# A change to a kernel

A Trainium2 kernel in raw Bass. Each change is traced through the code before it is run; then its result is given, and at the end why.

## The inputs

From the reference program:

~~~python
kernel_name = 'mk_decoder_postln_d1_seqx_r8_f940e2'
~~~

The reference program's inputs, by name, type and shape:

~~~text
x: float32 [16, 128, 256]
fside_S2_0: float32 [128]
ctx_2048: float32 [16, 128, 256]
L0_attn_wq: float32 [256, 256]
L0_attn_wk: float32 [256, 256]
L0_attn_wv: float32 [256, 256]
L0_attn_wo: float32 [256, 256]
L0_attn_fq1_w: float32 [16, 16]
L0_attn_fq1_b: float32 [16]
L0_attn_fq2_w: float32 [16, 16]
L0_attn_fq2_b: float32 [16]
L0_attn_fk1_w: float32 [16, 16]
L0_attn_fk1_b: float32 [16]
L0_attn_fk2_w: float32 [16, 16]
L0_attn_fk2_b: float32 [16]
L0_attn_norm_w: float32 [16]
L0_xattn_k: float32 [16, 256]
L0_ffn_gate_W_packed: int32 [2048, 128]
L0_ffn_gate_scales: float32 [2048, 8]
L0_ffn_up_W_packed: int32 [2048, 128]
L0_ffn_up_scales: float32 [2048, 8]
L0_ffn_down_W_packed: int32 [256, 1024]
L0_ffn_down_scales: float32 [256, 64]
~~~

## The kernel

This version passes the check below. Parts that the changes do not touch are left out, as marked.

~~~python
import concourse.bass as bass
from concourse import mybir
from contextlib import ExitStack
F32 = mybir.dt.float32
F32R = mybir.dt.float32r
I32 = mybir.dt.int32
F16 = mybir.dt.float16
ALU = mybir.AluOpType
ACT = mybir.ActivationFunctionType
AX = mybir.AxisListType
P = 128
B, S, D = 16, 128, 256
H, DK = 16, 16
NB = 4
G = B // NB
T = NB * S
KT = D // P
HT = 8
CH, CI = 16, 8
F = 2048
NT = F // P
# ... lines 22 to 24 left out
NU_S = KT * NB
# ... lines 26 to 28 left out
def count(eng, sem, per_group, g, k):
    value = per_group * g + k
    if isinstance(value, int) and value <= 0:
        return
    eng.wait_ge(sem, value)
def nothing(*_):
    pass
def decoder_layer(nc, x, xT, ctx, ctxT, wq, wk, wvT, woT, fT, bias, skip, toep,
# ... lines 37 to 42 left out
    with ExitStack() as stack:
# ... lines 44 to 54 left out
        ident = sb("ident", [P, P])
        causal = sb("causal", [P, P])
        head_one = sb("head_one", [P, HT, DK])
        skip_mat = sb("skip_mat", [P, CH, CI])
# ... lines 59 to 74 left out
        x_sb = sb("x_sb", [P, NB, D])
        ctxT_sb = sb("ctxT_sb", [P, KT, T])
        res_sb = ctxT_sb[:].rearrange("p k (b t) -> p (k b t)", b=NB).rearrange("p (b f) -> p b f", f=D)
# ... lines 78 to 84 left out
        fac_sb = prod_sb = kT_sb
        v_sb = sb("v_sb", [P, NB, HT, 3 * DK])
        ctx_sb = sb("ctx_sb", [P, NB, D])
# ... lines 88 to 90 left out
        ve = sb("ve", [P, 3, NB])
        st = sb("st", [P, 3, NB, 6])
        mv = sb("mv", [P, 3, NB, 2])
        x2_sb = sb("x2_sb", [P, NB, D])
        qbd = sb("qbd", [P, 4, T])
        q_two = qbd[:].rearrange("p u (k c) -> p u k c", c=S)
        kv_sb = qbd[:, 0:2, :]
        z_sb = qbd[:, 2:4, :]
        front_ps = stack.enter_context(nc.psum_tensor("front_bank", [P, 4, T], F32))
        psum = [None] * 4 + [stack.enter_context(nc.psum_tensor(f"bank{i}", [P, T], F32)) for i in range(4, 8)]
        fb = [front_ps[:, i, :] for i in range(4)]
        def o_part(mt):
            return front_ps[:, :, 256 + mt * S:256 + (mt + 1) * S]
        def factor_part(mt):
            return front_ps[:, :, mt * S:(mt + 1) * S]
        def by_seq(tile, mt):
            return tile[:, mt, :].rearrange("p (b t) -> p b t", t=S)
        gate_ps, up_ps = psum[4], psum[5]
        down_ps = psum[6:8]
        skip_ps = x2T_ps = psum[4:6]
# ... lines 111 to 124 left out
        x2hi_ready, gelu_ready, ihi_ready, whi_ready = sems(
            "x2hi_ready", "gelu_ready", "ihi_ready", "whi_ready")
        dve_const, bd_ready, qk_ready, sm_ready, on_ready, z_ready, conv_ready = sems(
            "dve_const", "bd_ready", "qk_ready", "sm_ready", "on_ready", "z_ready", "conv_ready")
        ms_ready, newton_step, rms_ready, half_ready, sk_ready, x2lo_ready, inter_ready, ilo_ready = sems(
            "ms_ready", "newton_step", "rms_ready", "half_ready", "sk_ready", "x2lo_ready", "inter_ready", "ilo_ready")
        shifted, masked, deq_ready, wlo_ready = sems("shifted", "masked", "deq_ready", "wlo_ready")
        y_ready, st_ready, mv_ready, ve_ready, ln_ready = (
            sems(*[f"{n}{i}" for i in (1, 2, 3)]) for n in ("y_ready", "st_ready", "mv_ready", "ve_ready", "ln_ready"))
# ... lines 134 to 137 left out
        last_mm, last_stored = sems("last_mm", "last_stored")
# ... lines 139 to 144 left out
        x2T_hi = sb("x2T_hi", [P, 2, T], F32R)
        x2T_lo = sb("x2T_lo", [P, 2, T], F32R)
        inter_hi = sb("inter_hi", [P, 2, T], F32R)
        raw_q = ctxT_sb
        raw_k = x1T_sb
        f_bd = gate_q[:].rearrange("p k (b s) -> p (k b) s", s=P)[:, 0:4, :]
        raw_wq = raw_q[:].rearrange("p k (a n) -> p (k a) n", n=D)[:, 0:KT, :]
        raw_wk = raw_k[:].rearrange("p k (a n) -> p (k a) n", n=D)[:, 0:KT, :]
        def channels(tile, kt, h):
            return tile[:, kt, :].rearrange("p (b c) -> p b c", c=S)[:, :, h * CI:(h + 1) * CI]
        def pairs(tile, i):
            return tile[:, i, :].rearrange("p (k b j i) -> p k b j i", k=KT, b=NB, i=CI)
        units = [(m, c) for c in range(NQ) for m in range(3)]
        NU = len(units)
        packed = [(gate_p, gate_s), (up_p, up_s), (down_p, down_s)]
        scores = [("score", u) for u in range(NU_S + 1)]
        conv = [("conv", h) for h in range(CH)]
        slots = [[] for _ in range(NT)]
        for n in range(4):
            slots[n] = scores[2 * n:2 * n + 2]
        pause = ("pause", 0)
        slots[4] = [scores[NU_S], ("squares", 0), ("squares", 1)]
        slots[5] = [("sums", 0), ("sums", 1), ("rms", 0)]
        slots[6] = [pause, pause, ("wide", 0)]
        slots[7] = [("factor", 0), pause, pause]
        slots[8] = [("outproj", 0), ("outproj", 1), pause]
        slots[9] = [("norm", 0), pause, ("x1T", 0)]
# ... lines 172 to 183 stand in the diff
                for _ in range(times):
                    for n in pieces:
                        unpack(n)
                        break
            def run(g, stages):
                for name, k in stages:
# ... lines 190 to 201 stand in the diff
                for stage in slots[s]:
                    run(0, [stage])
                    if with_piece(*stage):
                        beside()
# ... lines 206 to 212 stand in the diff
            turn(G - 2, G - 1, None)
            for s in range(NT):
                slot(G - 1, None, s)
            finish()
        def spread_waits(eng, g, u):
            mt, b = u // NB, u % NB
            count(eng, qk_ready, 4, g, 2 * mt + 1)
            if u >= 4:
                count(eng, s_mm, NU_S, g, u - 3)
            elif u < 2:
                count(eng, y_mm, 16, g, 0)
                count(eng, conv_ready, 16, g, 0)
            return mt, b
        block = stack.enter_context(nc.Block())
        @block.sync
        def _(sp):
            def load_xT(g, tok):
                count(sp, v_mm, 2, g, 0)
                sp.dma_start(xT_sb[:], xT_v[:, :, bass.ds(tok, T)]).then_inc(ld_xT, 16)
            def load(g):
                tok, seq = (g * T, g * NB) if isinstance(g, int) else (sp.snap(g * T), sp.snap(g * NB))
                if not isinstance(g, int) or g:
                    load_xT(g, tok)
                if isinstance(g, int):
                    sp.wait_ge(*((z_ready, 16 * g) if g else (fold_mm, 4)))
# ... lines 238 to 241 left out
                sp.dma_start(x_sb[:], x_v[:, bass.ds(seq, NB), :]).then_inc(ld_x, 16)
                sp.dma_start(ctx_sb[:], ctx_v[:, bass.ds(seq, NB), :]).then_inc(ld_ctx, 16)
# ... lines 244 to 260 left out
            with sp.Fori(2, G) as g:
                load(g)
            for j in range(2):
                sp.wait_ge(res_ready, NB * (G - 1) + 2 * j + 2)
                pair = slice(2 * j, 2 * j + 2)
                at = (G - 1) * NB + 2 * j
                sp.dma_start(out_v[:, at:at + 2, :], res_sb[:, pair]).then_inc(last_stored, 16)
            sp.wait_ge(stored, 16 * (G - 1))
            sp.wait_ge(last_stored, 32)
        @block.gpsimd
        def _(pool):
            nc.gpsimd.memset(ident[:], 0.0).then_inc(filled, 1)
            nc.gpsimd.memset(causal[:], 1.0).then_inc(filled, 1)
            nc.gpsimd.memset(head_one[:], 1.0).then_inc(filled, 1)
            nc.gpsimd.memset(skip_mat[:], 1.0).then_inc(filled, 1)
# ... lines 276 to 278 left out
            masks = ((head_one, HT, DK), (skip_mat, CH, CI))
# ... lines 280 to 286 left out
            nc.gpsimd.affine_select(out=ident[:], in_=ident[:], compare_op=ALU.not_equal, fill=1.0,
# ... lines 288 to 291 left out
            def rstd(g, ln):
                for j in range(2):
                    count(pool, ve_ready[ln], 2, g, j + 1)
                    nc.gpsimd.tensor_tensor(ve[:, ln, 2 * j:2 * j + 2], ve[:, ln, 2 * j:2 * j + 2],
                                            minus_half[:].broadcast_to([P, 2]), ALU.pow).then_inc(rstd_ready[ln], 1)
            def spread(g, u):
                mt, b = spread_waits(pool, g, u)
                nc.gpsimd.tensor_tensor(q_two[:, u % 4, 0:2],
                                        qT_sb[:, mt, b * S:(b + 1) * S].unsqueeze(1).broadcast_to([P, 2, S]),
                                        half_sel[:].unsqueeze(2).broadcast_to([P, 2, S]),
                                        ALU.mult).then_inc(spread_ready[1], 1)
            def score(g, u):
                if u + 2 < NU_S and u % 2:
                    spread(g, u + 2)
            def norm(g, _):
                rstd(g, 0)
            def x1T(g, _):
                products(g, 0)
            def skip_products(g, j):
                count(pool, x1_ready, NB, g, NB)
                count(pool, ld_ctx, 16, g, 16)
                count(pool, s_mm, NU_S, g, NU_S)
                nc.gpsimd.tensor_tensor(prod_sb[:, j, :], x_sb[:, 2 * j:2 * j + 2].rearrange("p b f -> p (b f)"),
                                        ctx_sb[:, 2 * j:2 * j + 2].rearrange("p b f -> p (b f)"), ALU.mult)\
                    .then_inc(prod_ready, 1)
            def conv(g, h):
                if h < CH - 1:
                    products(g, h + 1)
                if h in (CH - 4, CH - 2):
                    skip_products(g, h // 2 + 2 - CH // 2)
            def products(g, h):
                if h == 0:
                    count(pool, ld_ctxT, 16, g, 16)
                    count(pool, s_mm, NU_S, g, NU_S)
                if h >= 2:
                    count(pool, y_mm, 16, g, h - 1)
                for kt in range(KT):
                    if h == 0:
                        count(pool, x1T_ready, 2, g, kt + 1)
                    v_i = channels(x1T_sb, kt, h).unsqueeze(2).broadcast_to([P, NB, CI, CI])
# ... lines 332 to 338 stand in the diff
                        beside(pair)
                    spread(g, 1)
                if done is not None:
                    rstd(done, 2)
# ... lines 343 to 349 stand in the diff
            def split_x(g):
                for kt in range(KT):
                    count(act, ld_xT, 16, g, 16)
                    nc.scalar.activation(xT_hi[:, kt, :], xT_sb[:, kt, :], ACT.Copy)\
                        .then_inc(xhi_ready, 1)
            act.dma_start(f_small[:], fT.rearrange("n p e -> p n e")).then_inc(ld_factors, 16)
            act.dma_start(b_small[:, 0:5], bias).then_inc(ld_small, 16)
            act.dma_start(skip_sb[:], skip).then_inc(ld_small, 16)
            act.dma_start(wv_sb[:], wvT.rearrange("(k p) n -> p k n", p=P)).then_inc(ld_wo, 16)
            act.dma_start(wo_sb[:], woT.rearrange("(k p) n -> p k n", p=P)).then_inc(ld_wo, 16)
            for i in range(4):
                if i == 2:
                    split_x(0)
                act.wait_ge(fold_mm, i + 1)
                nc.scalar.activation(fold_hi[:, i].rearrange("p k n -> p (k n)"), fb[i][:, :], ACT.Copy)\
                    .then_inc(foldhi_ready, 1)
            act.wait_ge(ld_wo, 32)
            nc.scalar.activation(wv_hi[:], wv_sb[:], ACT.Copy).then_inc(wvhi_ready, 1)
            act.wait_ge(filled, 6)
            act.wait_ge(bd_ready, 1)
            def unpack(step):
                n = step - 1
# ... lines 372 to 376 left out
            def proj(g, p):
# ... lines 378 to 382 left out
                nc.scalar.activation(gate_q[:, (p // 2) % 2, :], fb[0][:, :], ACT.Identity,
                                     scale=DK ** -0.5 if is_q else 1.0,
                                     bias=b_small[:, 5:6] if is_q else b_small[:, 3:4]).then_inc(q2_ready, 1)
            def vproj(g, j):
                count(act, v_mm, 2, g, j + 1)
                count(act, o_mm, NU_S, g, 0)
                nc.scalar.activation(
                    v_sb[:, 2 * j:2 * j + 2].rearrange("p b t (w e) -> p (b t) w e", e=DK)[:, :, 0:3:2, :],
                    fb[2 + j][:, :].rearrange("p (n w e) -> p n w e", w=2, e=DK), ACT.Copy).then_inc(v_ready, 1)
            def spread(g, u):
                mt, b = spread_waits(act, g, u)
                for k in range(2):
                    last = nc.scalar.activation(q_two[:, u % 4, k], qT_sb[:, mt, b * S:(b + 1) * S],
                                                ACT.Copy, scale=half_sel[:, k:k + 1])
                last.then_inc(spread_ready[0], 1)
            def score(g, u):
# ... lines 399 to 405 left out
            def wide(g, _):
# ... lines 407 to 411 left out
            def factor(g, _):
# ... lines 413 to 415 left out
            def x1T(g, _):
                for j in range(KT):
                    count(act, x1T_mm, 2, g, j + 1)
                    nc.scalar.activation(x1T_sb[:, j, :], fb[2 + j][:, :], ACT.Copy).then_inc(x1T_ready, 1)
# ... lines 420 to 425 left out
            def conv(g, h):
                if h + NTOEP - 1 < CH:
                    load_filter(g, h + NTOEP - 1)
            def norm(g, _):
                for h in range(NTOEP - 1):
                    load_filter(g, h)
            def turn(done, prev, g, beside=nothing):
                if g is not None:
# ... lines 434 to 440 left out
                if prev is not None:
                    for w in range(2):
                        count(act, x2T_mm, 2, prev, w + 1)
                        nc.scalar.activation(x2T_hi[:, w, :], x2T_ps[w][:, :], ACT.Copy).then_inc(x2hi_ready, 1)
                if g is not None:
                    vproj(g, 1)
            def gelu(g, n):
                count(act, gate_mm, NT, g, n + 1)
                if n >= 2:
                    count(act, down_mm, NT, g, n - 1)
                nc.scalar.activation(inter[:, n % 2, :], gate_ps[:, :], ACT.Gelu_apprx_tanh).then_inc(gelu_ready, 1)
            def inner_hi(g, n):
                count(act, inter_ready, NT, g, n + 1)
                if n >= 2:
                    count(act, down_mm, NT, g, n - 1)
                nc.scalar.activation(inter_hi[:, n % 2, :], inter[:, n % 2, :], ACT.Copy).then_inc(ihi_ready, 1)
            schedule(act, turn, {"score": score, "squares": squares, "wide": wide, "factor": factor, "x1T": x1T,
                                 "norm": norm, "conv": conv},
                     gelu, inner_hi, nothing, unpack, nothing)
        @block.vector
        def _(dve):
            def split_x(g):
                for kt in range(KT):
                    count(dve, xhi_ready, 2, g, kt + 1)
                    nc.vector.tensor_tensor(xT_lo[:, kt, :], xT_sb[:, kt, :],
                                            xT_hi[:, kt, :].bitcast(F32), ALU.subtract).then_inc(xlo_ready, 1)
            dve.wait_ge(ld_factors, 16)
            dve.wait_ge(const_ready, 4)
            for i in range(4):
                nc.vector.tensor_tensor(f_bd[:, i, :].rearrange("p (h e) -> p h e", e=DK), head_one[:],
                                        f_small[:, i, :].unsqueeze(1).broadcast_to([P, HT, DK]), ALU.mult)\
# ... lines 472 to 474 left out
            nc.vector.tensor_reduce(half_sel[:], head_one[:, :, 0].rearrange("p (r k) -> p k r", k=2), AX.X, ALU.add)\
                .then_inc(dve_const, 1)
            nc.vector.tensor_scalar(skip_mat[:], skip_mat[:], skip_sb[:, 0:1], None, ALU.mult).then_inc(dve_const, 1)
            nc.vector.tensor_scalar(b_small[:, 5:6], b_small[:, 1:2], DK ** -0.5, None, ALU.mult).then_inc(bd_ready, 1)
            dve.wait_ge(ld_wo, 32)
            nc.vector.tensor_scalar(wo_sb[:], wo_sb[:], b_small[:, 4:5], None, ALU.mult).then_inc(dve_const, 1)
            for i in range(4):
# ... lines 482 to 484 left out
                nc.vector.tensor_tensor(fold_lo[:, i].rearrange("p k n -> p (k n)"), fb[i][:, :],
                                        fold_hi[:, i].rearrange("p k n -> p (k n)").bitcast(F32), ALU.subtract)\
                    .then_inc(foldlo_ready, 1)
            dve.wait_ge(wvhi_ready, 1)
            nc.vector.tensor_tensor(wv_lo[:], wv_sb[:], wv_hi[:].bitcast(F32), ALU.subtract)\
                .then_inc(wvlo_ready, 1)
            dve.wait_ge(dve_const, 8)
            def unpack(n):
# ... lines 493 to 500 left out
                if 0 <= q < NU:
                    m, c = units[q]
                    dve.wait_ge(whi_ready, q + 1)
                    nc.vector.tensor_tensor(ffn_lo[:, m, :, c * QC:(c + 1) * QC], weight[:, q % 2],
                                            ffn_hi[:, m, :, c * QC:(c + 1) * QC].bitcast(F32), ALU.subtract)\
                        .then_inc(wlo_ready, 1)
                if n < NU:
# ... lines 508 to 512 left out
                    nc.vector.scalar_tensor_tensor(weight[:, n % 2], code_f16, 2.0 ** 14,
                                                   raw_s[:, n % 2].unsqueeze(1).broadcast_to([P, 2, QC]),
                                                   ALU.mult, ALU.mult).then_inc(deq_ready, 1)
            def proj(g, p):
# ... lines 517 to 523 left out
                nc.vector.scalar_tensor_tensor((qT_sb if is_q else kT_sb)[:, mt, :], fb[1][:, :],
                                               b_small[:, 0:1] if is_q else b_small[:, 2:3],
                                               gate_q[:, (p // 2) % 2, :], ALU.add, ALU.mult).then_inc(qk_ready, 1)
            def score(g, u):
# ... lines 528 to 531 left out
                nc.vector.tensor_tensor(sc_sb.rearrange("p (r k) c -> p r k c", k=2),
                                        front_ps[:, :, 0:2 * P].rearrange("p r (k c) -> p r k c", c=P),
                                        causal[:].unsqueeze(1).unsqueeze(1).broadcast_to([P, 4, 2, P]), ALU.mult)\
                    .then_inc(sm_ready, 1)
            def rms(g, _):
# ... lines 537 to 539 left out
                nc.vector.tensor_scalar(mean_sq[:], fb[0][:, 0:NB * H], 1.0 / DK, RMS_EPS, ALU.mult, ALU.add)\
# ... lines 541 to 545 left out
                nc.vector.tensor_scalar(inv_rms[:].bitcast(I32), newton[:].bitcast(I32), -1, 0x5f3759df,
                                        ALU.mult, ALU.add).then_inc(newton_step, 1)
                for i in range(3):
                    count(dve, newton_step, STEPS, g, 3 * i + 2)
                    nc.vector.tensor_tensor(newton[:], inv_rms[:], inv_rms[:], ALU.mult).then_inc(newton_step, 1)
                    count(dve, newton_step, STEPS, g, 3 * i + 3)
                    nc.vector.scalar_tensor_tensor(newton[:], newton[:], -0.5, mean_sq[:], ALU.mult, ALU.mult)\
                        .then_inc(newton_step, 1)
                    count(dve, newton_step, STEPS, g, 3 * i + 4)
                    nc.vector.scalar_tensor_tensor(inv_rms[:], newton[:], 1.5, inv_rms[:], ALU.add, ALU.mult)\
                        .then_inc(rms_ready if i == 2 else newton_step, 1)
            def factor(g, _):
                count(dve, o_mm, NU_S, g, NU_S)
                count(dve, rT_ready, 2, g, 2)
                for mt in range(KT):
                    nc.vector.tensor_tensor(by_seq(o_sb, mt), o_part(mt), by_seq(fac_sb, mt), ALU.mult)\
                        .then_inc(on_ready, 1)
            def stats(g, ln, tile, j):
                for b in (2 * j, 2 * j + 1):
                    if b == 2:
                        count(dve, st_ready[ln], NB, g, 2)
                    nc.vector.bn_stats(st[:, ln, b, :], tile[:, b, :]).then_inc(st_ready[ln], 1)
                if j == 0:
                    return
                for b in (0, 1):
                    nc.vector.bn_aggr(mv[:, ln, b, :], st[:, ln, b, :]).then_inc(mv_ready[ln], 1)
                count(dve, st_ready[ln], NB, g, 4)
                count(dve, mv_ready[ln], NB, g, 2)
                nc.vector.tensor_scalar(ve[:, ln, 0:2], mv[:, ln, 0:2, 1], LN_EPS, None, ALU.add).then_inc(ve_ready[ln], 1)
                for b in (2, 3):
                    nc.vector.bn_aggr(mv[:, ln, b, :], st[:, ln, b, :]).then_inc(mv_ready[ln], 1)
                count(dve, mv_ready[ln], NB, g, NB)
                nc.vector.tensor_scalar(ve[:, ln, 2:4], mv[:, ln, 2:4, 1], LN_EPS, None, ALU.add).then_inc(ve_ready[ln], 1)
            def normalise(g, ln, tile, into):
                for b in range(NB):
                    if b % 2 == 0:
                        count(dve, rstd_ready[ln], 2, g, b // 2 + 1)
                    nc.vector.tensor_scalar(into[:, b, :], tile[:, b, :], mv[:, ln, b, 0:1], ve[:, ln, b:b + 1],
                                            ALU.subtract, ALU.mult).then_inc(ln_ready[ln], 1)
            def outproj(g, j):
                count(dve, wo_mm, 2, g, j + 1)
                count(dve, ld_x, 16, g, 16)
                both = x_sb[:, 2 * j:2 * j + 2].rearrange("p b f -> p (b f)")
                nc.vector.tensor_tensor(both, fb[j][:, :], both, ALU.add).then_inc(y_ready[0], 1)
                count(dve, y_ready[0], 2, g, j + 1)
                stats(g, 0, x_sb, j)
            def norm(g, _):
                normalise(g, 0, x_sb, x_sb)
            def conv(g, h):
                if h:
                    conv_sum(g, h - 1)
            def conv_sum(g, h):
                count(dve, y_mm, 16, g, h + 1)
                count(dve, ld_ctxT, 16, g, 16)
                if h >= 2:
                    count(dve, conv_ready, 16, g, h - 1)
                for lt in range(KT):
                    c_i = channels(ctxT_sb, lt, h).unsqueeze(2).broadcast_to([P, NB, CI, CI])
                    last = nc.vector.tensor_tensor(pairs(z_sb, h % 2)[:, lt],
                                                   fb[h % 2][:, :].rearrange("p (k b j i) -> p k b j i", k=KT, b=NB, i=CI)[:, lt],
                                                   c_i, ALU.mult)
                last.then_inc(z_ready, 1)
# ... lines 608 to 635 stand in the diff
                    if not isinstance(g, int) or g:
                        split_x(g)
                if done is not None:
                    total(done)
                if prev is not None:
                    x2_half(prev, 0)
                    x2_rest(prev, 0)
                if g is not None:
                    proj(g, 1)
                    beside(0)
                if prev is not None:
                    x2_half(prev, 1)
                if g is not None:
                    proj(g, 3)
                    beside(1)
                if prev is not None:
                    x2_rest(prev, 1)
                if g is not None:
                    proj(g, 5)
                    beside(2)
                if prev is not None:
                    if done is not None:
                        count(dve, y_ready[2], 2, done, 2)
                    normalise(prev, 1, x_sb, x2_sb)
                if g is not None:
                    proj(g, 7)
                    beside(3)
                if done is not None:
                    count(dve, y_ready[2], 2, done, 2)
# ... lines 665 to 676 stand in the diff
                    count(dve, down_mm, NT, g, n - 1)
                nc.vector.tensor_tensor(inter_lo[:, n % 2, :], inter[:, n % 2, :], inter_hi[:, n % 2, :].bitcast(F32),
                                        ALU.subtract).then_inc(ilo_ready, 1)
            def inner(g, n):
                count(dve, up_mm, NT, g, n + 1)
                count(dve, gelu_ready, NT, g, n + 1)
                nc.vector.tensor_tensor(inter[:, n % 2, :], up_ps[:, :], inter[:, n % 2, :], ALU.mult).then_inc(inter_ready, 1)
            def finish():
                g = G - 1
                dve.wait_ge(stored, 16 * g)
                for j in range(2):
# ... lines 688 to 694 stand in the diff
                        nc.vector.bn_stats(st[:, 2, b, :], res_sb[:, b, :]).then_inc(st_ready[2], 1)
                for j in range(2):
                    pair = slice(2 * j, 2 * j + 2)
                    dve.wait_ge(st_ready[2], NB * g + 2 * j + 2)
                    for b in (2 * j, 2 * j + 1):
                        nc.vector.bn_aggr(mv[:, 2, b, :], st[:, 2, b, :]).then_inc(mv_ready[2], 1)
                    dve.wait_ge(mv_ready[2], NB * g + 2 * j + 2)
                    nc.vector.tensor_scalar(ve[:, 2, pair], mv[:, 2, pair, 1], LN_EPS, None, ALU.add)\
                        .then_inc(ve_ready[2], 1)
                for b in range(NB):
                    dve.wait_ge(rstd_ready[2], 2 * g + b // 2 + 1)
# ... lines 706 to 712 stand in the diff
            for i in range(4):
                pe.wait_ge(dve_const, i + 1)
                raw = raw_wq if i < 2 else raw_wk
                for kt in range(KT):
                    for mt in range(KT):
                        at = kt * D + mt * P
                        last = nc.tensor.matmul(fb[i][:, at:at + P], raw[:, mt, kt * P:(kt + 1) * P], f_bd[:, i, :],
                                                start=True, stop=True)
                last.then_inc(fold_mm, 1)
            pe.wait_ge(ld_wo, 32)
            pe.wait_ge(dve_const, 8)
            def keep_busy(g, times):
                if isinstance(g, int) and g == 0:
                    for _ in range(times):
                        nc.tensor.matmul(down_ps[1][:, :], fold_hi[:, 0, 0, 0:P], xT_hi[:, 0, :],
                                         start=True, stop=True, skip_group_check=True)
            def split_mm(ps, w_hi, w_lo, x_hi, x_lo, start, stop):
                nc.tensor.matmul(ps, w_hi, x_lo, start=start, stop=False, skip_group_check=True)
                nc.tensor.matmul(ps, w_lo, x_hi, start=False, stop=False, skip_group_check=True)
                return nc.tensor.matmul(ps, w_hi, x_hi, start=False, stop=stop, skip_group_check=True)
            def proj(g, p):
                mt, is_k, first = p // 4, p % 4 // 2, p % 2
                if p == 0:
                    count(pe, z_ready, 16, g, 0)
# ... lines 737 to 744 left out
                for kt in range(KT):
                    if p == 0:
                        count(pe, xlo_ready, 2, g, kt + 1)
                    last = split_mm(fb[first][:, :], fold_hi[:, i, kt, cols], fold_lo[:, i, kt, cols],
                                    xT_hi[:, kt, :], xT_lo[:, kt, :], kt == 0, kt == KT - 1)
                last.then_inc(proj_mm, 1)
            def vproj(g, j):
                if j == 0:
                    count(pe, half_ready, 2, g, 0)
                    if isinstance(g, int) and g == 0:
                        pe.wait_ge(wvlo_ready, 1)
                for b in (2 * j, 2 * j + 1):
                    for kt in range(KT):
                        toks = slice(b * S, (b + 1) * S)
                        last = split_mm(fb[2 + j][:, (b % 2) * D:(b % 2 + 1) * D], xT_hi[:, kt, toks],
                                        xT_lo[:, kt, toks], wv_hi[:, kt, :], wv_lo[:, kt, :],
                                        kt == 0, kt == KT - 1)
                last.then_inc(v_mm, 1)
            def score(g, u):
                if u:
# ... lines 765 to 769 left out
                    for odd in range(2):
                        for pair in range(4):
                            last = nc.tensor.matmul(
                                front_ps[32 * pair:32 * pair + 32, b, 256 + mt * S:256 + (mt + 1) * S],
                                v_sb[:, b, 4 * mt + pair, DK * odd:DK * odd + 2 * DK],
                                sc_sb[:, 2 * pair + odd, :], start=odd == 0, stop=odd == 1)
                    last.then_inc(o_mm, 1)
                if u < NU_S:
# ... lines 778 to 782 left out
                    for r in range(4):
                        rows = slice(32 * r, 32 * r + 32)
                        last = nc.tensor.matmul(front_ps[:, r, 0:2 * P].rearrange("p (k c) -> p k c", c=P),
                                                kT_sb[rows, mt, b * S:(b + 1) * S], q_two[rows, u % 4, 0:2],
                                                start=True, stop=True)
                    last.then_inc(s_mm, 1)
                keep_busy(g, 8 if u < NU_S else 4)
            def sums(g, mt):
                count(pe, sq_ready, 2, g, 2)
                for b in range(NB):
                    at = b * H + mt * HT
                    last = nc.tensor.matmul(fb[0][:, at:at + HT], rms_sb[:, mt, b * S:(b + 1) * S], head_sel[:],
                                            start=True, stop=True)
                last.then_inc(ms_mm, 1)
                if mt == KT - 1:
                    keep_busy(g, 15)
            def factor(g, _):
                count(pe, wide_ready, 1, g, 1)
                wide = rms_sb[:].rearrange("p k t -> p (k t)")
                for mt in range(KT):
                    for b in range(NB):
                        at = b * D + mt * P
                        last = nc.tensor.transpose(front_ps[:, b, mt * S:(mt + 1) * S], wide[:, at:at + P], ident[:])
                    last.then_inc(rT_mm, 1)
                keep_busy(g, 8)
            def outproj(g, j):
                count(pe, on_ready, 2, g, 2)
                for b in (2 * j, 2 * j + 1):
                    for kt in range(KT):
                        last = nc.tensor.matmul(fb[j][:, (b % 2) * D:(b % 2 + 1) * D],
                                                o_sb[:, kt, b * S:(b + 1) * S], wo_sb[:, kt, :],
                                                start=kt == 0, stop=kt == KT - 1)
                last.then_inc(wo_mm, 1)
                if j:
                    keep_busy(g, 10)
            def x1T(g, _):
                for b in range(NB):
                    count(pe, x1_ready, NB, g, b + 1)
                    for j in range(KT):
                        last = nc.tensor.transpose(fb[2 + j][:, b * S:(b + 1) * S], x_sb[:, b, j * P:(j + 1) * P],
                                                   ident[:])
                        if b == NB - 1:
                            last.then_inc(x1T_mm, 1)
                keep_busy(g, 4)
            def conv(g, h):
                count(pe, ld_toep[h % NTOEP], 16 * CH // NTOEP, g, 16 * (h // NTOEP + 1))
                count(pe, kv_ready, 32, g, 2 * h + 1)
                if h >= 2:
                    count(pe, z_ready, 16, g, h - 1)
                n = NB * CI * CI
                diag, off = toep_sb[:, h % NTOEP, 0:P], toep_sb[:, h % NTOEP, P:2 * P]
                kv = kv_sb[:, h % 2, :]
                nc.tensor.matmul(fb[h % 2][:, 0:n], diag, kv[:, 0:n], start=True, stop=True)
# ... lines 836 to 846 stand in the diff
                        for lt in range(KT):
# ... lines 848 to 866 stand in the diff
                    vproj(g, 0)
                if prev is not None:
                    x2T(prev)
                if g is not None:
                    vproj(g, 1)
            def weights_ready(g, n, m):
                if isinstance(g, int) and g == 0 and n % 2 == 0:
                    pe.wait_ge(wlo_ready, 3 * (n // 2) + m)
            def down(g, n, pair_done=None):
                weights_ready(g, n, 3)
                count(pe, ihi_ready, NT, g, n + 1)
                count(pe, ilo_ready, NT, g, n + 1)
                cols = slice(n // 2 * D, (n // 2 + 1) * D)
                for b in range(NB):
                    toks = slice(b * S, (b + 1) * S)
                    last = split_mm(down_ps[b // 2][:, (b % 2) * D:(b % 2 + 1) * D],
                                    inter_hi[:, n % 2, toks], inter_lo[:, n % 2, toks],
                                    ffn_hi[:, 2, n % 2, cols], ffn_lo[:, 2, n % 2, cols],
                                    n == 0 and b % 2 == 0, n == NT - 1)
                    if pair_done is not None and b % 2:
                        last.then_inc(pair_done, 1)
                if pair_done is None:
                    last.then_inc(down_mm, 1)
            def times_x2(g, n, m, ps, free, done):
                weights_ready(g, n, m + 1)
                if n:
                    count(pe, free, NT, g, n)
                cols = slice(n * P, (n + 1) * P)
                for w in range(2):
                    if n == 0 and m == 0:
                        count(pe, x2hi_ready, 2, g, w + 1)
                        count(pe, x2lo_ready, 2, g, w + 1)
                    last = split_mm(ps[:, :], ffn_hi[:, m, w, cols], ffn_lo[:, m, w, cols],
                                    x2T_hi[:, w, :], x2T_lo[:, w, :], w == 0, w == 1)
                last.then_inc(done, 1)
            def gate(g, n):
                times_x2(g, n, 0, gate_ps, gelu_ready, gate_mm)
            def up(g, n):
                times_x2(g, n, 1, up_ps, inter_ready, up_mm)
            def down_before(g, n):
# ... lines 907 to 913 stand in the diff
    from concourse.bass_utils import run_bass_kernel_spmd
    a = {name.removeprefix("L0_"): np.asarray(v) for name, v in inputs.items()}
    heads = HT
    taps = a["xattn_k"]
    padded = np.concatenate([np.zeros((CH, P - 1), taps.dtype), taps], axis=1)
    toep = padded[:, P - 1 + np.arange(2 * P)[None, :] - np.arange(P)[:, None]]
    def by_input(packed):
        t = packed.reshape(NT // 2, P, 2, -1).transpose(3, 0, 2, 1)
        return t.reshape(t.shape[0], -1)
    def down_rows(packed):
        t = packed.T.reshape(NT // 2, -1, D).transpose(1, 0, 2)
        return t.reshape(t.shape[0], -1)
    arrays = {
        "x": a["x"],
        "xT": a["x"].transpose(2, 0, 1).reshape(D, B * S),
        "ctx": a["ctx_2048"],
        "ctxT": a["ctx_2048"].transpose(2, 0, 1).reshape(D, B * S),
        "wq": a["attn_wq"],
        "wk": a["attn_wk"],
        "wvT": a["attn_wv"].T,
        "woT": a["attn_wo"].T,
        "fT": np.stack([np.tile(a[f"attn_{n}_w"].T, (heads, 1)) for n in ("fq1", "fq2", "fk1", "fk2")]),
# ... lines 936 to 950 left out
    out = nc.dram_tensor("out_0", (B, S, D), F32, kind="ExternalOutput").ap()
# ... lines 952 to 954 left out
~~~

## The check

Each version is built for the chip and then run in the instruction-level simulator with its race detector on. The run must end, and the outputs must be finite and agree with the reference within bounds. A version can fail by a data race, a semaphore race, a deadlock, NaN or inf, wrong values, a read of memory that it has not written, or a refusal by the build. The simulator fills memory that was never written with NaN and refuses most reads of bytes that still belong to an earlier tile.

## Change 1, to the kernel above

~~~diff
--- before.py
+++ after.py
@@ -172,12 +172,31 @@
         slots[10] = [pause, pause, conv[0]]
         for n in range(5):
             slots[11 + n] = conv[3 * n + 1:3 * n + 4]
+        last_slots = [[] for _ in range(NT)]
+        last_slots[0], last_slots[1], last_slots[2] = scores[0:2], scores[2:5], scores[5:8]
+        for n in range(4, 11):
+            last_slots[n - 1] = slots[n]
+        for n in range(3):
+            last_slots[10 + n] = conv[5 * n + 1:5 * n + 6]
+        join = [("join", k) for k in range(6)]
+        last_slots[13], last_slots[14], last_slots[15] = join[0:3], join[3:6], [("norm2", 0)]
+        def stages(g, s, third):
+            now = (last_slots if g == G - 1 else slots)[s]
+            cut = (0, 1, 2, 2) if len(now) == 2 else [-(-len(now) // 3) if i == 1 and len(now) < 4 else i * len(now) // 3
+                                                      for i in range(4)]
+            return now[cut[third]:cut[third + 1]]
         def with_piece(name, k):
             return name in ("rms", "wide", "factor", "norm") or name == "score" and k < NU_S
         SECOND = [(0, 1, 0) if 3 <= s <= 9 else (0, 0, 0) for s in range(NT)]
         START = 1
         FIRST = START + 4 + sum(with_piece(*stage) for slot in slots for stage in slot)
         UNITS_FIRST = FIRST + 2
+        def is_last(g):
+            return g == G - 1
+        def x2_of(g):
+            return x_sb if is_last(g) else x2_sb
+        def skip_bank(g, j):
+            return fb[j] if is_last(g) else skip_ps[j]
         def schedule(eng, turn, front, gate, up, down, unpack, finish):
             pieces = iter(range(NU + 2))
             def beside(times=1):
@@ -190,12 +209,11 @@
                     if name in front:
                         front[name](g, k)
             def slot(prev, g, s, times=(0, 0, 0)):
-                each = -(-len(slots[s]) // 3)
                 for i, part in enumerate((gate, up, down)):
                     beside(times[i])
                     part(prev, s)
                     if g is not None:
-                        run(g, slots[s][i * each:(i + 1) * each])
+                        run(g, stages(g, s, i))
             beside(START)
             turn(None, None, 0, lambda pair: beside(1))
             for s in range(NT):
@@ -206,7 +224,7 @@
             turn(None, 0, 1, lambda pair: beside(pair // 2))
             for s in range(NT):
                 slot(0, 1, s, SECOND[s])
-            with eng.Fori(2, G) as g:
+            for g in range(2, G):
                 turn(g - 2, g - 1, g)
                 for s in range(NT):
                     slot(g - 1, g, s)
@@ -332,7 +350,7 @@
                     c_j = channels(ctxT_sb, kt, h).unsqueeze(3).broadcast_to([P, NB, CI, CI])
                     nc.gpsimd.tensor_tensor(pairs(kv_sb, h % 2)[:, kt], v_i, c_j, ALU.mult).then_inc(kv_ready, 1)
             def turn(done, prev, g, beside=nothing):
-                if prev is not None:
+                if prev is not None and not is_last(prev):
                     rstd(prev, 1)
                 if g is not None:
                     for pair in range(4):
@@ -343,7 +361,9 @@
                     at = done * NB if isinstance(done, int) else pool.snap(done * NB)
                     count(pool, res_ready, NB, done, NB)
                     pool.dma_start(out_v[:, bass.ds(at, NB), :], res_sb).then_inc(stored, 16)
-            schedule(pool, turn, {"score": score, "norm": norm, "x1T": x1T, "conv": conv}, nothing, nothing, nothing, nothing,
+            def norm2(g, _):
+                rstd(g, 1)
+            schedule(pool, turn, {"score": score, "norm": norm, "norm2": norm2, "x1T": x1T, "conv": conv}, nothing, nothing, nothing, nothing,
                      lambda: rstd(G - 1, 2))
         @block.scalar
         def _(act):
@@ -608,28 +628,56 @@
                 count(dve, z_ready, 16, g, h + 1)
                 nc.vector.tensor_reduce(conv_sb[:, :, :, h * CI:(h + 1) * CI], pairs(z_sb, h % 2), AX.X, ALU.add)\
                     .then_inc(conv_ready, 1)
-            def x2_half(g, j):
-                both = x_sb[:, 2 * j:2 * j + 2].rearrange("p b f -> p (b f)")
-                ctx2 = ctx_sb[:, 2 * j:2 * j + 2].rearrange("p b f -> p (b f)")
+            def pair_of(tile, j):
+                return tile[:, 2 * j:2 * j + 2].rearrange("p b f -> p (b f)")
+            def gated_skip(g, j):
                 count(dve, skip_mm, 2, g, j + 1)
-                nc.vector.tensor_tensor(ctx2, skip_ps[j][:, :], ctx2, ALU.mult).then_inc(sk_ready, 1)
+                nc.vector.tensor_tensor(pair_of(ctx_sb, j), skip_bank(g, j)[:, :], pair_of(ctx_sb, j), ALU.mult)\
+                    .then_inc(sk_ready, 1)
+            def add_conv(g, j):
                 count(dve, cT_mm, 2, g, j + 1)
-                nc.vector.tensor_tensor(both, fb[2 + j][:, :], both, ALU.add).then_inc(half_ready, 1)
-            def x2_rest(g, j):
-                both = x_sb[:, 2 * j:2 * j + 2].rearrange("p b f -> p (b f)")
-                ctx2 = ctx_sb[:, 2 * j:2 * j + 2].rearrange("p b f -> p (b f)")
+                nc.vector.tensor_tensor(pair_of(x_sb, j), fb[2 + j][:, :], pair_of(x_sb, j), ALU.add)\
+                    .then_inc(half_ready, 1)
+            def add_skip(g, j):
                 count(dve, half_ready, 2, g, j + 1)
                 count(dve, sk_ready, 2, g, j + 1)
-                nc.vector.tensor_tensor(both, both, ctx2, ALU.add).then_inc(y_ready[1], 1)
+                nc.vector.tensor_tensor(pair_of(x_sb, j), pair_of(x_sb, j), pair_of(ctx_sb, j), ALU.add)\
+                    .then_inc(y_ready[1], 1)
+            def x2_half(g, j):
+                gated_skip(g, j)
+                add_conv(g, j)
+            def x2_rest(g, j):
+                add_skip(g, j)
                 count(dve, y_ready[1], 2, g, j + 1)
                 stats(g, 1, x_sb, j)
+            def join(g, k):
+                if k == 0:
+                    conv_sum(g, CH - 1)
+                elif k == 1:
+                    gated_skip(g, 0)
+                    gated_skip(g, 1)
+                elif k == 2:
+                    add_conv(g, 0)
+                    add_conv(g, 1)
+                elif k == 3:
+                    x2_rest(g, 0)
+                elif k == 4:
+                    add_skip(g, 1)
+                else:
+                    count(dve, y_ready[1], 2, g, 2)
+                    stats(g, 1, x_sb, 1)
+            def norm2(g, _):
+                normalise(g, 1, x_sb, x2_of(g))
             def total(done):
                 count(dve, down_mm, NT, done, NT)
                 for j in range(2):
                     nc.vector.tensor_tensor(res_sb[:, 2 * j:2 * j + 2].rearrange("p b f -> p (b f)"), down_ps[j][:, :],
-                                            x2_sb[:, 2 * j:2 * j + 2].rearrange("p b f -> p (b f)"), ALU.add)\
+                                            x2_of(done)[:, 2 * j:2 * j + 2].rearrange("p b f -> p (b f)"), ALU.add)\
                         .then_inc(y_ready[2], 1)
             def turn(done, prev, g, beside=nothing):
+                if prev is not None and is_last(prev):
+                    last_turn(done, prev)
+                    return
                 if prev is not None:
                     conv_sum(prev, CH - 1)
                 if g is not None:
@@ -665,12 +713,21 @@
                     stats(done, 2, res_sb, 0)
                     stats(done, 2, res_sb, 1)
                 if prev is not None:
-                    for w in range(2):
-                        count(dve, x2hi_ready, 2, prev, w + 1)
-                        nc.vector.tensor_tensor(x2T_lo[:, w, :], x2T_ps[w][:, :], x2T_hi[:, w, :].bitcast(F32),
-                                                ALU.subtract).then_inc(x2lo_ready, 1)
+                    split_x2(prev)
                 if done is not None:
                     normalise(done, 2, res_sb, res_sb)
+            def split_x2(g):
+                for w in range(2):
+                    count(dve, x2hi_ready, 2, g, w + 1)
+                    nc.vector.tensor_tensor(x2T_lo[:, w, :], x2T_ps[w][:, :], x2T_hi[:, w, :].bitcast(F32),
+                                            ALU.subtract).then_inc(x2lo_ready, 1)
+            def last_turn(done, prev):
+                split_x2(prev)
+                total(done)
+                count(dve, y_ready[2], 2, done, 2)
+                stats(done, 2, res_sb, 0)
+                stats(done, 2, res_sb, 1)
+                normalise(done, 2, res_sb, res_sb)
             def split(g, n):
                 count(dve, ihi_ready, NT, g, n + 1)
                 if n >= 2:
@@ -688,7 +745,7 @@
                     pair = slice(2 * j, 2 * j + 2)
                     dve.wait_ge(last_mm, j + 1)
                     nc.vector.tensor_tensor(res_sb[:, pair].rearrange("p b f -> p (b f)"), down_ps[j][:, :],
-                                            x2_sb[:, pair].rearrange("p b f -> p (b f)"), ALU.add)\
+                                            x2_of(g)[:, pair].rearrange("p b f -> p (b f)"), ALU.add)\
                         .then_inc(y_ready[2], 1)
                     dve.wait_ge(y_ready[2], 2 * g + j + 1)
                     for b in (2 * j, 2 * j + 1):
@@ -706,7 +763,7 @@
                     nc.vector.tensor_scalar(res_sb[:, b, :], res_sb[:, b, :], mv[:, 2, b, 0:1], ve[:, 2, b:b + 1],
                                             ALU.subtract, ALU.mult).then_inc(res_ready, 1)
             schedule(dve, turn, {"score": score, "rms": rms, "factor": factor, "outproj": outproj, "norm": norm,
-                                 "conv": conv}, nothing, inner, split, unpack, finish)
+                                 "conv": conv, "join": join, "norm2": norm2}, nothing, inner, split, unpack, finish)
         @block.tensor
         def _(pe):
             pe.wait_ge(ld_fold, 32)
@@ -836,11 +893,14 @@
                 nc.tensor.matmul(fb[h % 2][:, n:2 * n], off, kv[:, 0:n], start=True, stop=False)
                 count(pe, kv_ready, 32, g, 2 * h + 2)
                 nc.tensor.matmul(fb[h % 2][:, n:2 * n], diag, kv[:, n:2 * n], start=False, stop=True).then_inc(y_mm, 1)
-            def conv_out(g):
+            def skips(g):
                 for j in range(2):
                     count(pe, prod_ready, 2, g, j + 1)
-                    nc.tensor.matmul(skip_ps[j][:, :], skip_mat[:].rearrange("p h i -> p (h i)"), prod_sb[:, j, :],
+                    if is_last(g):
+                        pe.wait_ge(z_ready, 16 * g + CH - 1 + j)
+                    nc.tensor.matmul(skip_bank(g, j)[:, :], skip_mat[:].rearrange("p h i -> p (h i)"), prod_sb[:, j, :],
                                      start=True, stop=True).then_inc(skip_mm, 1)
+            def conv_back(g):
                 count(pe, conv_ready, 16, g, 16)
                 for j in range(2):
                     for b in (2 * j, 2 * j + 1):
@@ -848,19 +908,33 @@
                             at = (b % 2) * D + lt * P
                             last = nc.tensor.transpose(fb[2 + j][:, at:at + P], conv_sb[:, lt, b, :], ident[:])
                     last.then_inc(cT_mm, 1)
+            def join(g, k):
+                if k == 0:
+                    skips(g)
+                elif k == 1:
+                    conv_back(g)
             def x2T(g):
-                count(pe, sk_ready, 2, g, 2)
+                if is_last(g):
+                    pe.wait_ge(gelu_ready, NT * g)
+                    pe.wait_ge(inter_ready, NT * g)
+                else:
+                    count(pe, sk_ready, 2, g, 2)
                 for b in range(NB):
                     count(pe, x2_ready, NB, g, b + 1)
                     for w in range(2):
-                        last = nc.tensor.transpose(x2T_ps[w][:, b * S:(b + 1) * S], x2_sb[:, b, w::2], ident[:])
+                        last = nc.tensor.transpose(x2T_ps[w][:, b * S:(b + 1) * S], x2_of(g)[:, b, w::2], ident[:])
                         if b == NB - 1:
                             last.then_inc(x2T_mm, 1)
             def turn(done, prev, g, beside=nothing):
+                if prev is not None and is_last(prev):
+                    x2T(prev)
+                    down(done, NT - 1)
+                    return
                 if done is not None:
                     down(done, NT - 1)
                 if prev is not None:
-                    conv_out(prev)
+                    skips(prev)
+                    conv_back(prev)
                 if g is not None:
                     for p in range(8):
                         proj(g, p)
@@ -907,7 +981,8 @@
                 if n:
                     down(g, n - 1)
             schedule(pe, turn, {"score": score, "sums": sums, "factor": factor, "outproj": outproj, "x1T": x1T,
-                                "conv": conv}, gate, up, down_before, nothing, lambda: down(G - 1, NT - 1, last_mm))
+                                "conv": conv, "join": join}, gate, up, down_before, nothing,
+                     lambda: down(G - 1, NT - 1, last_mm))
 def kernel(**inputs):
     import numpy as np
     import concourse.bacc as bacc
~~~

### Trace

1. The diff, hunk by hunk.
 - Schedule tables: new `last_slots` (lengths 2, 3, 3, then 3 for slots 3–9, 5 for 10–12, 3, 3, 1), `join`, `stages` with its `cut`, `is_last`, `x2_of`, `skip_bank`.
 - `slot` uses `stages(g, s, i)`. `Fori(2, G)` becomes a Python loop over g = 2, 3.
 - Pool: no `rstd(prev, 1)` in the last turn; new stage `norm2` on `ve[:, 1]` and `rstd_ready[1]`.
 - DVE: x2 helpers are split up; `join`, `norm2`, `split_x2` and `last_turn` touch `ctx_sb`, `x_sb`, `fb[0..3]`, `x2T_ps`, `down_ps`. `x2_of` appears in `total` and `finish`.
 - PE: `conv_out` becomes `skips` (banks `fb[j]` for the last group) and `conv_back`; `x2T` takes new waits; the last turn runs `x2T` before `down`.

2. Static loop. With G = B // NB = 4 the trips are g = 2 and g = 3. `count` skips only values of at most 0, so every wait has the number the dynamic form had. Pool's `at` becomes a plain integer. The sync engine keeps its own `Fori`, and its printed waits do not change.

3. `cut` for the ordinary lengths. Length 2 gives (0, 1, 2, 2). Length 3 gives 0, 1, 2, 3. Length 5 gives 0, 5//3 = 1, 10//3 = 3, 5. Each stage is issued once in these cases, in order. Every entry of `slots` has length 2 or 3, so groups 0 to 2 schedule as before.

4. `cut` for length 1, which is `last_slots[15] = [("norm2", 0)]`. Element i = 0 is 0. Element i = 1 satisfies `i == 1 and len(now) < 4`, giving -(-1 // 3) = 1. Element i = 2 is 2 * 1 // 3 = 0. Element i = 3 is 1. So `cut` is [0, 1, 0, 1]. Third 0 is `now[0:1]`, which is `norm2`. Third 1 is `now[1:0]`, which is empty. Third 2 is `now[0:1]`, which is `norm2` again. Does something drop the repeat? `run` calls `front[name](g, k)` for each entry with no memory of earlier calls. `norm2` is therefore issued twice for g = 3 on both Pool and DVE.

5. Pool's double `norm2`. `rstd(3, 1)` waits for `ve_ready[1]` at 2*3+1 = 7 and then 8, and raises `ve[:, 1, ...]` in place to the power -0.5, taking `rstd_ready[1]` to 7 and 8. The second call waits on the same 7 and 8, already reached, and runs the power again on the same four columns, taking the semaphore to 9 and 10. `up` and `down` are `nothing` on Pool, so nothing stands between the two calls.

6. DVE's side. The first `normalise(3, 1, x_sb, x_sb)` waits for `rstd_ready[1]` at 7 (b = 0, 1) and 8 (b = 2, 3), then reads `ve[:, 1, b:b+1]` as a pointer scalar. Does Pool's second power wait for those reads? Its only wait is `ve_ready[1]`, raised by `stats` before either normalise; no Pool wait names `ln_ready[1]`. The write to `ve[:, 1, 0:2]` and the DVE read of the same bytes are unordered. The Trainium skill says engines are independent processors ordered only by semaphores, so this is a real conflict.

7. The second `normalise` on DVE again asks for only 7 and 8. Pool's second power raises 9 and 10, for which nothing on DVE waits. Its read of `ve` is thus unordered against the second power as well, and may see rsqrt or the fourth-root form.

8. PE against the second normalise. The order on DVE in slot 15 is `norm2`, `inner(2, 15)`, `split(2, 15)`, `norm2`, then `last_turn`. PE's `x2T(3)` waits for `gelu_ready` 48, `inter_ready` 48 and `ln_ready[1]` (assuming `x2_ready`, whose binding is left out, is that) at 13 to 16. The first normalise brings it to 16 and `inner(2, 15)` brings `inter_ready` to 48, so PE may transpose `x_sb[:, b, w::2]` while the second normalise rewrites `x_sb[:, b, :]`. That is a second unordered pair. Even if every order were lucky, `x_sb` would be normalised twice, so values would be wrong too.

9. Could a deadlock come before this? Slot 13: PE `skips(3)` waits for `z_ready` 48+15 = 63 and 64. `conv_sum(3, 15)` in DVE's `join` 0 gives the 64th, and needs `y_mm` 64 from `conv` 15 in slot 12. `join` 1 on DVE needs `skip_mm` 7 and 8 from that `skips`. `join` 2 needs `cT_mm` from `conv_back`, which PE issues after `up(2, 13)`; that needs only `inter_ready` from `inner(2, 12)`. No cycle appears.

10. Bank reuse in the join. `fb[0]` was last read by `conv_sum` 14, and the wait at 63 covers it. `fb[1]` was last read by `conv_sum` 15, and 64 covers it. `fb[2]` and `fb[3]` were read by ACT in `x1T`, before the products that feed the convolutions. Closed by `pe.wait_ge(z_ready, 16 * g + CH - 1 + j)` and by `count(pe, conv_ready, 16, g, 16)`.

11. `x2_sb` keeps group 2's rows, since group 3 normalises into `x_sb`. `total(2)` and `finish` each read the right tile through `x2_of`. For `x2T_ps`, the banks 4 and 5 are free once `gelu_ready` and `inter_ready` reach 48.

12. `skip_products` 0 and 1 come at h = 12 and 14, and their `prod_ready` feeds `skips`. So `gated_skip` may overwrite `ctx_sb` after `skip_mm`: ordered. The `stats` split over `join` 3 and 5 keeps its waits on `st_ready` and `mv_ready`.

13. Weighing. The join's bank and tile reuse is guarded. The fault is the one-entry slot whose cut points 0, 1, 0, 1 issue `norm2` twice. It builds, since no operand changes kind, and every wait is already reached, so nothing hangs. The forecast is that the race detector should report an unordered Pool write against a DVE read of `ve[:, 1]` (or the DVE write against the PE read of `x_sb`) before any comparison of values; wrong values rank second.

Verdict before the run: it fails with a data race (chance of passing: 4 in 100).

### Result

The version failed with a data race.

~~~text
RaceCondition: Single-core race (core 0)
READ(ve) without proper synchronization with prior op WRITE(ve) which is Pool instruction #190, but this READ is only synchronized with Pool instructions through #189.
Prior Instruction I-510 :  PL TensorTensor wait:S[ve_ready2]>=7 out=[dt.float32@ve_set+4:[[12, 128], [1, 2]]] in=[dt.float32@ve_set+4:[[12, 128], [1, 2]], dt.float32@minus_half_set:[[1, 128], [0, 2]]] op=AluOpType.pow  update:S[rstd_ready2]++1
Current Instruction I-514 :  PL TensorTensor wait:S[ve_ready2]>=7 out=[dt.float32@ve_set+4:[[12, 128], [1, 2]]] in=[dt.float32@ve_set+4:[[12, 128], [1, 2]], dt.float32@minus_half_set:[[1, 128], [0, 2]]] op=AluOpType.pow  update:S[rstd_ready2]++1
~~~

## Trying a fix

Step 4 found the fault and step 5 its Pool half: I-510 and I-514 are the `j == 0` power of `rstd(3, 1)`, both waiting for `ve_ready2` at 7, both on `ve_set+4`. The length-1 cut points 0, 1, 0, 1 must become 0, 1, 1, 1.

~~~diff
--- before.py
+++ after.py
@@ -183,5 +183,5 @@
         def stages(g, s, third):
             now = (last_slots if g == G - 1 else slots)[s]
-            cut = (0, 1, 2, 2) if len(now) == 2 else [-(-len(now) // 3) if i == 1 and len(now) < 4 else i * len(now) // 3
+            cut = (0, 1, len(now), len(now)) if len(now) < 3 else [-(-len(now) // 3) if i == 1 and len(now) < 4 else i * len(now) // 3
                                                       for i in range(4)]
             return now[cut[third]:cut[third + 1]]
~~~

Length 1 now gives 0, 1, 1, 1, and lengths 2, 3 and 5 keep their cuts. Pool and DVE each issue `norm2` once, so `rstd_ready[1]` ends at 8 and `x_sb` is final before `inner(2, 15)`. No wait needed the extra increments. The risk is a fault in the join or in `last_turn` that the first report hid; the printed waits cover their banks and tiles, though the binding of `x2_ready` is left out. Chance of passing: 88 in 100.

The patched version passed the check.

The run confirms that issuing `norm2` once for group 3 passes the check; the patched version was not run on a chip. The patch cures the fault and gives up no overlap and no part of the change. The first try says the cut points "must become 0, 1, 1, 1", but that is too strong: 0, 0, 1, 1 or 0, 0, 0, 1 would also issue the one entry once, in a later third. No other printed length repeats an entry.

## Why change 1 failed

The deciding rule, from the message, is that a Pool read of what an earlier Pool instruction wrote needs a wait on that write's completion or an explicit drain between them, and a wait already met before that write orders nothing. The Trainium skill's GPSIMD page adds that consecutive Pool instructions are not a barrier between cores.

Before the change, the slices `i * each` to `(i + 1) * each` could not overlap, and `rstd(prev, 1)` ran once per turn.

Both instructions cover the same partitions, so each core rereads its own bytes; the hazard that the skill page describes is a read of partitions that a different core wrote, which this pair is not. The duplication itself harms a chip: `ve` is raised twice, `x_sb` is normalised twice, and DVE and PE accesses conflict (not run).

The trace in hindsight. The forecast of a data race was right. Step 4 decided it; steps 5 to 8 follow the consequences soundly.

Step 13 is false in "report an unordered Pool write against a DVE read of `ve[:, 1]` (or the DVE write against the PE read of `x_sb`)": the reported pair is Pool's second `pow` reading what its first wrote. Step 5 had both instructions and the spent waits, yet did not name that pair.

Step 8 rests on the left-out binding of `x2_ready`, and says so. The DVE and PE pairs of steps 6 to 8 vanish in the patched version, since the second `norm2` is gone. Its pass fits steps 9 to 12, in the simulator.

To carry over. When a schedule list is cut into parts by computed indices, evaluate the cut points for every length that occurs, including 1, and check that they start at 0, end at the length and never decrease. On Pool, the check reports an in-place stage issued twice as a race with itself when no wait or explicit drain between the two covers the first call's write.
